# A change to a kernel

A Trainium2 kernel in raw Bass for eight cores. Each change is traced through the code before it is run; then its result is given, and at the end why.

## The inputs

From the reference program:

~~~python
kernel_name = 'mk_seq_preln_d1_jaxref_1024_3f63fe'
def setup_inputs(seed: int = 0):
    np.random.seed(seed)
    _w = jnp.asarray
    def _L0_attn_setup():
        import jax, jax.numpy as jnp
        import numpy as np
        N_HEAD = 16
        HEAD_DIM = 64
        N_LATENTS = N_HEAD // 2
        PAGE_SIZE = 16
        ROPE_THETA = 10000.0
        def _apply_rope(x, theta=ROPE_THETA):
            B, H, T, D = x.shape
            pos = jnp.arange(T, dtype=jnp.float32)
            freqs = 1.0 / theta ** (jnp.arange(0, D, 2, dtype=jnp.float32) / D)
            ang = pos[:, None] * freqs[None, :]
            cos, sin = (jnp.cos(ang), jnp.sin(ang))
            xr = x.reshape(B, H, T, D // 2, 2)
            x0, x1 = (xr[..., 0], xr[..., 1])
            out = jnp.stack([x0 * cos - x1 * sin, x0 * sin + x1 * cos], axis=-1)
            return out.reshape(B, H, T, D)
        key = jax.random.key(seed)
        ks = jax.random.split(key, 9)
        B, T, C, D = (1, 2048, 1024, HEAD_DIM)
        L = N_LATENTS
        x = jax.random.normal(ks[0], (B, T, C), dtype=jnp.float32)
        w = lambda k, shp: jax.random.normal(k, shp, dtype=jnp.float32) * 0.02
        return {'x': x, 'Wq': w(ks[1], (C, C)), 'Wk': w(ks[2], (C, C)), 'Wv': w(ks[3], (C, C)), 'lat_k': jax.random.normal(ks[4], (1, L, D), dtype=jnp.float32) / np.sqrt(D), 'lat_v': jax.random.normal(ks[5], (1, L, D), dtype=jnp.float32) / np.sqrt(D), 'W_lk': w(ks[6], (D, C)), 'W_lv': w(ks[7], (D, C)), 'W_out': w(ks[8], (C, C))}
    _L0_attn_in = _L0_attn_setup()
    def _L0_ffn_setup():
        import jax, jax.numpy as jnp
        import numpy as np
        E = 8
        TOP_K = 2
        D = 1024
        H = 2 * D
        key = jax.random.key(seed)
        k0, k1, k2, k3, k4 = jax.random.split(key, 5)
        scale = 0.02
        x = jax.random.normal(k0, (4, 2048, D), dtype=jnp.float32)
        Wg = jax.random.normal(k1, (D, E), dtype=jnp.float32) * scale
        W1 = jax.random.normal(k2, (E, D, H), dtype=jnp.float32) * scale
        W2 = jax.random.normal(k3, (E, D, H), dtype=jnp.float32) * scale
        W3 = jax.random.normal(k4, (E, H, D), dtype=jnp.float32) * scale
        return {'x': x, 'Wg': Wg, 'W1': W1, 'W2': W2, 'W3': W3}
    _L0_ffn_in = _L0_ffn_setup()
    _d = {
        "L0_attn_x": _L0_attn_in["x"],
        "L0_attn_Wq": _L0_attn_in["Wq"],
        "L0_attn_Wk": _L0_attn_in["Wk"],
        "L0_attn_Wv": _L0_attn_in["Wv"],
        "L0_attn_lat_k": _L0_attn_in["lat_k"],
        "L0_attn_lat_v": _L0_attn_in["lat_v"],
        "L0_attn_W_lk": _L0_attn_in["W_lk"],
        "L0_attn_W_lv": _L0_attn_in["W_lv"],
        "L0_attn_W_out": _L0_attn_in["W_out"],
        "L0_ffn_Wg": _L0_ffn_in["Wg"],
        "L0_ffn_W1": _L0_ffn_in["W1"],
        "L0_ffn_W2": _L0_ffn_in["W2"],
        "L0_ffn_W3": _L0_ffn_in["W3"],
    }
    _x0 = _d["L0_attn_x"]
    _d["L0_attn_x"] = jax.random.normal(jax.random.fold_in(jax.random.key(seed), 1), (2, 8192, 1024), dtype=_x0.dtype)
    del _x0
    return _d
~~~

## The kernel

This version passes the check below. Parts that the changes do not touch are left out, as marked.

~~~python
import numpy as np
import ml_dtypes
import concourse.bass as bass
import concourse.mybir as mybir
from concourse import bacc
from concourse.bass_utils import run_bass_kernel_spmd
F32 = mybir.dt.float32
BF16 = mybir.dt.bfloat16
I32 = mybir.dt.int32
U32 = mybir.dt.uint32
AF = mybir.ActivationFunctionType
ALU = mybir.AluOpType
AX = mybir.AxisListType
B = 2
DM = 1024
NCH = 8
NPAIR = 8
# ... lines 18 to 20 left out
NEXP = 8
NFC = 16
# ... lines 23 to 26 left out
OWN = 2048
NBLK = 16
NTILE = 4
# ... lines 30 to 35 left out
NWR = 14
NPIECE = 24 * NEXP
# ... lines 38 to 51 left out
    kind, i, p, kb = UNITS[u]
    return 0 if kind == "lat" or kb < 16 * i else 128 * ((kb - 16 * i) // 4)
def seg_of(u):
    kind, i, p, kb = UNITS[u]
    return SEGN[i, p, kb // 8]
def reckon():
    job = {}
    def put(item, engine, ns, *after):
        job[item] = (engine, ns, after)
# ... lines 61 to 107 left out
    for i in range(4):
# ... lines 109 to 120 left out
        for a in ts:
            vv(a, 1)
# ... lines 123 to 129 stand in the diff
            io, po, jo = SEGS[s - NKV]
            old = [(("A", NUMBER["key", io, po, 8 * jo + 6]), 0)]
        need = [(("KS", 2 * j + n, p // 2), 3000) for n in range(2)]
        need += [(("VS", 2 * j + n, p // 4), 3000) for n in range(2)]
        put(("SL", s), "SP", 120, *old, *need)
# ... lines 135 to 141 left out
    before = [None, None]
    for u, (kind, i, p, kb) in enumerate(UNITS):
# ... lines 144 to 179 left out
    for b in range(NBLK):
        i, tb = divmod(b, 4)
        put(("XR", b), "SP", 60, *([(("XM", b - 2), 0), (("X2S", b - 2), 4000)] if b >= 2 else [(("NM", 4), 0)]))
        for hf in range(2):
            fill("OP", (b, hf), 1740, ("OE", b, hf), "DVE", 700, (("WO",), 14000),
                 *[((("NM", 8 * i + p)), 120) for p in range(NPAIR)], more=[(("XR", b), land)])
# ... lines 186 to 192 stand in the diff
        fill("RK", (b,), 150, ("PO", b), "DVE", 4500, (("TP", b), 120), more=[(("GE", b), 150)])
        put(("SC", b), "POOL", 2500, (("PO", b), 150))
    last = [((k, a, 3, 1), 0) for a in range(12, 16) for k in ("KP+", "VP+")] + [(("QP+", 3, 3, 1), 0)]
    for n in range(NWR):
        put(("PL", n), "POOL", 1100, *last)
# ... lines 198 to 208 left out
    at = {x: 0.0 for x in job}
# ... lines 210 to 291 left out
def heapq_pop(heap):
    top = heap[0]
    x = heap.pop()
    if heap:
        heap[0] = x
        n = 0
        while True:
# ... lines 299 to 303 left out
            if heap[n][:2] <= heap[m][:2]:
                break
# ... lines 306 to 324 stand in the diff
    order, _, _ = reckon()
    nth = {}
# ... lines 327 to 351 left out
    def inp(name, shape, dt=F32):
        return nc.dram_tensor(name, shape, dt, kind="ExternalInput").ap()
# ... lines 354 to 361 left out
    latk = inp("latk", [64, NLAT])
    latv = inp("latv", [64, 32])
    wg = inp("wg", [128, NCH * NEXP])
    wuvy = inp("wuvy", [NPIECE, 128, 2048])
    ctab = inp("ctab", [128, T], BF16)
# ... lines 367 to 380 stand in the diff
    def sb(name, shape, dt, at=None):
        size = int(np.prod(shape[1:])) * (2 if dt == BF16 else 4)
        size = -(-size // 32) * 32
        off = place[0] if at is None else at
        if at is None:
            place[0] += size
# ... lines 387 to 409 stand in the diff
    st6 = sb("st6", [128, 2, 6], F32)
    st62 = sb("st62", [128, 2, 6], F32)
# ... lines 412 to 421 left out
    eq = sb("eq", [128, 2, 2, NEXP], F32)
    selb = sb("selb", [128, 2, NEXP], BF16)
    dif = sb("dif", [128, 2, 2], F32)
    exg = sb("exg", [128, 2, 1], F32)
# ... lines 426 to 432 stand in the diff
    wx_sb = sb("wx_sb", [128, NCH, DM], BF16)
    wv_sb = sb("wv_sb", [128, NCH, DM], BF16)
    wq_sb = wx_sb
    wo_sb = sb("wo_sb", [128, NCH, DM], BF16)
# ... lines 437 to 444 left out
    xs = sb("xs", [128, 2, DM], F32)
    qsl = sb("qsl", [128, NQS, TT], BF16)
    attnb = sb("attnb", [128, NAT, TT], BF16)
# ... lines 448 to 458 stand in the diff
    latv_sb = sb("latv_sb", [64, 32], BF16, at=x2at + 4160)
    ring = sb("ring", [128, NWR, 16, 128], BF16, at=base)
    at = base + NWR * 4096
    xtm = sb("xtm", [128, NCH, 4, TT], BF16, at=at)
    hat = at + 32768
    hid = sb("hid", [128, NFC, 2, 2, TT], BF16, at=hat)
# ... lines 465 to 472 stand in the diff
        return pF[:, bank_of[x], :]
    def second(x):
# ... lines 475 to 477 left out
    with nc.Block() as blk:
        @blk.sync
        def _(sp):
# ... lines 481 to 486 stand in the diff
                    m = x[1]
                    if m >= 2:
                        sp.wait_ge(S["d_stat"], nth["ST", m - 2])
                    sp.dma_start(out=xs[:, m % 2, :], in_=xr[128 * m:128 * (m + 1), :]).then_inc(S[f"ld_s{m % 2}"], 16)
                elif kind == "CL":
                    a = x[1]
                    if a >= NXB:
                        sp.wait_ge(S["d_k"], nth["KE", a - NXB, 3, 1])
# ... lines 495 to 505 stand in the diff
                    if s >= NKV:
                        io, po, jo = SEGS[s - NKV]
# ... lines 508 to 523 left out
                elif kind == "XR":
                    b = x[1]
                    if b >= 2:
                        sp.wait_ge(S["d_xn"], nth["XM", b - 2])
                        sp.wait_ge(S[f"st_x{b % 2}"], 16 * (b // 2))
                    else:
                        sp.wait_ge(S["d_lv"], 2)
                    sp.dma_start(out=x2[:, b % 2, :], in_=xr[TT * b:TT * b + 128, :]).then_inc(S[f"ld_r{b % 2}"], 16)
# ... lines 532 to 579 stand in the diff
                        a = x[1]
                        if a >= NXB:
# ... lines 582 to 613 left out
                                    in_=vsb[:, n % 2, :, :, :].rearrange("p r k c -> p r (k c)")).then_inc(S[f"st_v{n % 2}"], 16)
                    elif kind == "SC":
# ... lines 616 to 625 stand in the diff
                            g.wait_ge(S["p_q"], 4 * 2 * NTILE)
# ... lines 627 to 648 stand in the diff
                old = bank_before[x]
                if old is None:
# ... lines 651 to 672 left out
                elif kind == "LG":
                    pe.wait_ge(S["d_top"], nth["TP", *key])
# ... lines 675 to 681 stand in the diff
                if begins:
                    bank_free(x)
# ... lines 684 to 812 left out
                elif kind in ("OP", "OP+"):
# ... lines 814 to 816 left out
                    if kind == "OP":
                        pe.wait_ge(S["ld_wo"], 16)
                        pe.wait_ge(S["d_nrm"], nth["NM", 8 * i + 7])
# ... lines 820 to 822 left out
                    if kind == "OP+":
                        m.then_inc(S["p_o"], 1)
                elif kind == "TR":
                    b = x[1]
                    pe.wait_ge(S["d_xn"], nth["XM", b])
# ... lines 828 to 835 left out
                elif kind == "RK":
                    b = x[1]
                    pe.wait_ge(S["d_top"], nth["TP", b])
                    if b:
                        pe.wait_ge(S["d_pos"], nth["PO", b - 1])
                    pe.matmul(fbank(x)[:, 0:NEXP], tri_b, selb[:, b % 2, :], start=True, stop=False)
# ... lines 842 to 847 stand in the diff
                    pe.wait_ge(S["d_xe"], n - 1)
                for kc in range(NCH):
                    m = pe.transpose(ps[2][:, n % 2, :].bitcast(BF16)[:, 128 * kc:128 * (kc + 1)], xrow[:, n % 3, 128 * kc:128 * (kc + 1)], ident_b)
                m.then_inc(S["p_xt"], 1)
            def rows_out(y):
                pe.wait_ge(S["a_ye"], y + 1)
                if y >= 2:
                    pe.wait_ge(S["d_yt"], y - 1)
# ... lines 856 to 858 left out
                m.then_inc(S["p_yt"], 1)
# ... lines 860 to 864 left out
            pe.wait_ge(S["d_m"], 1)
            for e in range(NEXP):
                pe.reg_load(many, mreg[0:1, e:e + 1])
                pe.move_shape([extent], [((one, many), (one, one), (one, one), (one, one))])
                pe.wait_ge(S["d_xe"], 16 * (e + 1))
                for c in range(NFC):
                    piece = 24 * e + c
                    for h in range(2):
                        v = 32 * e + 2 * c + h
                        if h == 0:
                            pe.wait_ge(W[piece % NWR], 16 * (piece // NWR + 1))
                        if e and v == 32 * e:
                            pe.wait_ge(S["a_ye"], 16 * e - 1)
                        elif e and v == 32 * e + 1:
                            rows_out(16 * e - 1)
                            pe.wait_ge(S["d_yt"], 16 * e)
                        if v >= 2:
                            pe.wait_ge(S["a_si"], v - 1)
# ... lines 883 to 887 left out
                        if e and v == 32 * e:
                            pe.wait_ge(S["a_ye"], 16 * e)
                        if v >= 2:
                            pe.wait_ge(S["d_h"], v - 1)
# ... lines 892 to 895 left out
                        m.then_inc(S["p_uv"], 1)
                pe.wait_ge(S["d_h"], 32 * (e + 1))
                for c in range(NCH):
                    piece = 24 * e + 16 + c
                    pe.wait_ge(W[piece % NWR], 16 * (piece // NWR + 1))
                    for h in range(2):
                        y = 16 * e + 2 * c + h
                        if y >= 2:
                            pe.wait_ge(S["a_ye"], y - 1)
# ... lines 905 to 909 left out
                        m.then_inc(S["p_y"], 1)
# ... lines 911 to 916 left out
        def _(a):
# ... lines 918 to 920 left out
            for x in order["ACT"]:
# ... lines 922 to 958 left out
                elif kind == "NR":
                    P = x[1]
                    a.wait_ge(S["p_n"], nth["N", P])
                    if P >= 2:
                        a.wait_ge(S["d_nrm"], nth["NM", P - 2])
# ... lines 964 to 967 left out
                elif kind == "R2":
                    b = x[1]
                    a.wait_ge(S["d_st2"], nth["XN", b])
                    if b >= 2:
                        a.wait_ge(S["d_xn"], nth["XM", b - 2])
# ... lines 973 to 977 left out
                elif kind == "GE":
                    b = x[1]
                    a.wait_ge(S["d_top"], nth["TP", b])
                    a.activation(exg[:, b % 2, :], dif[:, b % 2, 0:1], AF.Exp).then_inc(S["a_gate"], 1)
            a.preload_act_table_set("silu_and_others")
            for e in range(NEXP):
                for v in range(32 * e, 32 * (e + 1)):
                    c, h = divmod(v - 32 * e, 2)
                    a.wait_ge(S["p_uv"], v + 1)
                    a.activation(hid[:, c, h, :, :], ps[2 * (v % 2)][:, :, :], AF.Silu).then_inc(S["a_si"], 1)
                for y in range(16 * e, 16 * (e + 1)):
                    a.wait_ge(S["p_y"], y + 1)
                    if y >= 3:
                        a.wait_ge(S["p_yt"], y - 2)
                    a.copy(ytm[:, y % 3, :, :], ps[y % 2][:, :, :]).then_inc(S["a_ye"], 1)
        @blk.vector
# ... lines 994 to 1000 stand in the diff
                    v.wait_ge(S["p_lk"], 1)
                    v.tensor_copy(lk_sb[:, :, 0:8], fbank(("LK",))[:, 0:64].rearrange("p (r c) -> p r c", c=8)).then_inc(S["d_lk"], 1)
# ... lines 1003 to 1008 left out
                elif kind == "CE":
# ... lines 1010 to 1012 left out
                    v.tensor_tensor(part, part, fbank(("CM", w, hf)).unsqueeze(1).broadcast_to([128, NCH, 512]), ALU.subtract).then_inc(S["d_cm"], 1)
                elif kind == "ST":
# ... lines 1015 to 1021 left out
                    v.bn_stats(st6[:, 1, :], xs[:, m % 2, 512:1024]).then_inc(S["d_x"], 1)
                    done += 1
                    v.wait_ge(S["d_x"], done)
                    v.bn_aggr(mv[:, t % NXB, b, :], st6[:, :, :]).then_inc(S["d_stat"], 1)
                elif kind == "RBE":
# ... lines 1027 to 1030 left out
                    v.tensor_tensor(part, part, fbank(("RB", t)).unsqueeze(1).broadcast_to([128, 2, TT]), ALU.mult).then_inc(S["d_tab"], 1)
                elif kind in ("KE", "QE"):
# ... lines 1033 to 1047 left out
                    if s == 0:
# ... lines 1049 to 1052 left out
                        v.tensor_tensor(d3, got, si, ALU.mult).then_inc(sem, 1)
                    else:
                        v.tensor_tensor(d2, got, si, ALU.mult)
                        v.tensor_tensor(d4, got, co, ALU.mult).then_inc(S["d_x"], 1)
                        done += 1
                        v.wait_ge(S["d_x"], done)
# ... lines 1059 to 1061 left out
                        v.tensor_tensor(rot_sb[:, n % 2, 1, :], tmp[:, 2, :], tmp[:, 3, :], ALU.add).then_inc(sem, 1)
                elif kind == "VE":
# ... lines 1064 to 1069 left out
                    v.tensor_single_scalar(vsb[:, n % 2, :, tb, :], fbank(("VP", t, tb, hf)).rearrange("p (r c) -> p r c", c=128),
                                           rate[:, t % NXB, tb:tb + 1], ALU.mult).then_inc(S["d_v"], 1)
                elif kind == "M":
# ... lines 1073 to 1077 left out
                    v.tensor_tensor(part, part, mask_sb[:, (kb + h) % 4, :].unsqueeze(1).broadcast_to([128, 2, 128]), ALU.mult).then_inc(S["d_mask"], 1)
                elif kind == "AC":
# ... lines 1080 to 1082 left out
                    if P >= 2:
                        v.wait_ge(S["p_n"], nth["N", P - 2])
                        v.wait_ge(S["d_nrm"], nth["NM", P - 2])
                    v.tensor_copy(denb[:, P % 2, :], pA[:, 1, :])
                    v.tensor_copy(avf[:, P % 2, :], pA[:, 0, :]).then_inc(S["d_acc"], 1)
                elif kind == "NM":
# ... lines 1089 to 1091 left out
                    if P >= NAT:
                        io, po = divmod(P - NAT, NPAIR)
                        v.wait_ge(S["p_o"], max(nth["OP+", 4 * io + n, hf] for n in range(4) for hf in range(2)))
                    v.tensor_tensor(attnb[:, P % NAT, :], avf[:, P % 2, :], inv[:, P % 2, :], ALU.mult).then_inc(S["d_nrm"], 1)
                elif kind == "OE":
                    b, hf = x[1:]
                    v.wait_ge(S["p_o"], nth["OP+", b, hf])
                    v.wait_ge(S[f"ld_r{b % 2}"], 16 * (b // 2 + 1))
                    part = x2[:, b % 2, 512 * hf:512 * (hf + 1)]
                    v.tensor_tensor(part, part, fbank(("OP", b, hf)), ALU.add).then_inc(S["d_o"], 1)
                elif kind == "XN":
                    b = x[1]
                    v.wait_ge(S["d_o"], nth["OE", b, 1])
                    if b >= 2:
                        v.wait_ge(S["d_xn"], nth["XM", b - 2])
                    ge(v, S["d_st2"], nth[x] - 1)
                    v.bn_stats(st62[:, 0, :], x2[:, b % 2, 0:512])
                    v.bn_stats(st62[:, 1, :], x2[:, b % 2, 512:1024]).then_inc(S["d_x"], 1)
                    done += 1
                    v.wait_ge(S["d_x"], done)
                    v.bn_aggr(mv2[:, b % 2, :], st62[:, :, :]).then_inc(S["d_st2"], 1)
                elif kind == "XM":
                    b = x[1]
                    v.wait_ge(S["a_rate2"], nth["R2", b])
                    v.wait_ge(S["d_st2"], nth["XN", b])
                    if b >= 2:
                        v.wait_ge(S[f"st_g{b % 2}"], 32 * (b // 2))
                        v.wait_ge(S["p_t"], nth["TR", b - 2])
                    v.tensor_scalar(xn2[:, b % 2, :], x2[:, b % 2, :], mv2[:, b % 2, 0:1], rate2[:, b % 2, 0:1],
                                    ALU.subtract, ALU.mult).then_inc(S["d_xn"], 1)
                elif kind == "TE":
                    b = x[1]
                    v.wait_ge(S["p_t"], nth["TR", b])
                    if b == 0:
                        v.wait_ge(S["st_z"], 16 * 16)
                    else:
                        v.wait_ge(S["p_l"], nth["LG", b - 1])
                    v.tensor_copy(xn2t[:, :, :].rearrange("p c n -> p (c n)"), fbank(("TR", b)).bitcast(BF16)).then_inc(S["d_xt"], 1)
                elif kind == "TP":
                    b = x[1]
                    w = b % 2
                    v.wait_ge(S["p_l"], nth["LG", b])
                    if b >= 2:
                        v.wait_ge(S["d_pos"], nth["PO", b - 2])
                    v.tensor_copy(lgt[:, w, :], fbank(("LG", b))[:, 0:NEXP]).then_inc(S["d_x"], 1)
                    v.wait_ge(S["d_x"], done + 1)
                    v.max(top8[:, w, :], lgt[:, w, :]).then_inc(S["d_x"], 1)
                    v.wait_ge(S["d_x"], done + 2)
                    v.max_index(idx8[:, w, :], top8[:, w, :], lgt[:, w, :])
                    v.tensor_tensor(dif[:, w, 0:1], top8[:, w, 1:2], top8[:, w, 0:1], ALU.subtract).then_inc(S["d_x"], 1)
                    v.wait_ge(S["d_x"], done + 3)
                    v.tensor_copy(idxf[:, w, :], idx8[:, w, 0:2]).then_inc(S["d_x"], 1)
                    v.wait_ge(S["d_x"], done + 4)
                    for r in range(2):
                        m = v.tensor_single_scalar(eq[:, w, r, :], iota8, idxf[:, w, r:r + 1], ALU.is_equal)
                    m.then_inc(S["d_x"], 1)
                    v.wait_ge(S["d_x"], done + 5)
                    done += 5
                    v.tensor_tensor(selb[:, w, :], eq[:, w, 0, :], eq[:, w, 1, :], ALU.add).then_inc(S["d_top"], 1)
                elif kind == "PO":
# ... lines 1152 to 1156 left out
                    ge(v, S["d_pos"], nth[x] - 1)
                    v.tensor_tensor(rk_sb[:, :], fbank(("RK", b))[:, 0:NEXP], e2048, ALU.add)
# ... lines 1159 to 1180 stand in the diff
            v.wait_ge(S["d_x"], done + 1)
            v.tensor_copy(mreg[:, :], cntf[:, :]).then_inc(S["d_x"], 1)
            v.wait_ge(S["d_x"], done + 2)
# ... lines 1184 to 1209 stand in the diff
                for u in range(32 * e, 32 * (e + 1)):
                    c, h = divmod(u - 32 * e, 2)
                    v.wait_ge(S["a_si"], u + 1)
                    part = hid[:, c, h, :, :]
# ... lines 1214 to 1233 stand in the diff
    om = 10000.0 ** (-half.astype(np.float64) / 32.0)
    blocks = []
    for n in range(16):
        own = [q] + [r for r in range(4) if r != q]
        blocks += [4 * n + r for r in own]
# ... lines 1239 to 1246 left out
    cst = np.zeros((128, 5, 128), np.float32)
    cst[:, 0, :] = np.eye(128)
    cst[:, 1, :] = 1.0
    cst[:, 2, :] = (s < t)
# ... lines 1251 to 1261 stand in the diff
    w = np.asarray(w, dtype=np.float32)
    return np.ascontiguousarray(w.reshape(-1, 128, w.shape[1]).transpose(1, 0, 2)).reshape(128, -1)
def make_in_maps(x, Wq, Wk, Wv, lat_k, lat_v, W_lk, W_lv, W_out, Wg, W1, W2, W3):
    col = np.array([(4 * g + j) * 64 + 2 * i + s for g in range(4) for s in range(2) for j in range(4) for i in range(32)])
    pair = np.array([h * 64 + 2 * i + s for h in range(16) for s in range(2) for i in range(32)])
# ... lines 1267 to 1282 left out
    for c in range(8):
        b, q = c // 4, c % 4
        tok, ctab, stab, masks, cst, csf = host_constants(q)
# ... lines 1286 to 1306 left out
~~~

## The check

Each version is built for the chip and then run in the instruction-level simulator with its race detector on. The run must end, and the outputs must be finite and agree with the reference within bounds. A version can fail by a data race, a semaphore race, a deadlock, NaN or inf, wrong values, a read of memory that it has not written, or a refusal by the build. The simulator fills memory that was never written with NaN and refuses most reads of bytes that still belong to an earlier tile.

## Change 1, to the kernel above

~~~diff
--- before.py
+++ after.py
@@ -123,7 +123,6 @@
         for a in ts:
             kq(a, 3)
         qq(i, 3)
-    put(("ZF",), "SP", 1000, (("SL", 1), 0))
     for s, (i, p, j) in enumerate(SEGS):
         old = []
         if s >= NKV:
@@ -186,7 +185,8 @@
         put(("XN", b), "DVE", 1700, (("OE", b, 1), 0))
         put(("X2S", b), "SP", 60, (("OE", b, 1), 150))
         put(("R2", b), "ACT", 600, (("XN", b), 150))
-        put(("XM", b), "DVE", 800, (("R2", b), 150), *([(("SC", b - 2), 5000)] if b >= 2 else []))
+        put(("XM", b), "DVE", 800, (("R2", b), 150), *([(("XB", b - 2), 4000)] if b >= 2 else []))
+        put(("XB", b), "SP", 60, (("XM", b), 150))
         fill("TR", (b,), 480, ("TE", b), "DVE", 800, (("XM", b), 120))
         fill("LG", (b,), 450, ("TP", b), "DVE", 2500, (("TE", b), 120))
         put(("GE", b), "ACT", 250, (("TP", b), 150))
@@ -306,19 +306,20 @@
             heap[n], heap[m] = heap[m], heap[n]
             n = m
     return top
+LAST = [0, 4, 8, 12] + [n for n in range(16) if n % 4]
 def ge(eng, sem, value):
     if value > 0:
         eng.wait_ge(sem, value)
 SEMS = (
     "ld_c ld_l ld_w0 ld_w1 ld_w2 ld_wo ld_q0 ld_q1 ld_q2 ld_q3 ld_q4 ld_q5 ld_s0 ld_s1 ld_r0 ld_r1 "
     "ld_x0 ld_x1 ld_x2 ld_x3 ld_t0 ld_t1 ld_t2 ld_t3 ld_kv0 ld_kv1 ld_kv2 ld_kv3 ld_kv4 "
-    "st_k0 st_k1 st_v0 st_v1 st_z st_x0 st_x1 st_g0 st_g1 "
+    "st_k0 st_k1 st_v0 st_v1 st_z st_x0 st_x1 st_g0 st_g1 st_l ld_li "
     "g_ms "
     "p_lk p_lv p_cm p_rb p_k p_q p_v p_s p_a p_n p_o p_t p_l p_r p_ct "
     "a_rate a_v a_exp a_inv a_rate2 a_gate a_x "
     "d_lk d_lv d_cm d_stat d_tab d_k d_q d_v d_mask d_acc d_nrm d_o d_st2 d_xn d_xt d_top d_pos d_m d_x "
-    "ld_g0 ld_g1 ld_g2 st_y p_xt p_uv p_y p_yt a_si a_ye d_xe d_h d_yt "
-    "ld_a0 ld_a1 g_y0 g_y1 d_sum st_o0 st_o1 "
+    "p_ix d_ix ld_g0 ld_g1 ld_g2 p_xt p_uv p_y p_yt a_si a_ye d_xe d_h d_yt "
+    "ld_a0 ld_a1 ld_a2 ld_f d_sum st_a0 st_a1 st_a2 st_f "
 )
 def build_nc():
     nc = bacc.Bacc("TRN2", target_bir_lowering=False, dynamic_dma_scratch_size=8192)
@@ -367,14 +368,13 @@
     stab = inp("stab", [128, T], BF16)
     masks = inp("masks", [128, 4, 128], BF16)
     cst = inp("cst", [128, 5, 128], BF16)
-    csf = inp("csf", [128, 160])
+    csf = inp("csf", [128, 176])
     y_out = nc.dram_tensor("y_out", [OWN, DM], F32, kind="ExternalOutput").ap()
     k_scr = nc.dram_tensor("k_scr", [DM, T], BF16).ap()
     q_scr = nc.dram_tensor("q_scr", [DM, OWN], BF16).ap()
     v_scr = nc.dram_tensor("v_scr", [NPAIR, 128, T], BF16).ap()
-    x2_scr = nc.dram_tensor("x2_scr", [OWN, DM], F32).ap()
-    g_scr = nc.dram_tensor("g_scr", [NEXP * OWN, DM], BF16).ap()
-    y_scr = nc.dram_tensor("y_scr", [NEXP * OWN, DM], BF16).ap()
+    xn_scr = nc.dram_tensor("xn_scr", [OWN, DM], BF16).ap()
+    lists = nc.dram_tensor("lists", [NEXP * OWN, 2], F32).ap()
     S = {name: nc.alloc_semaphore(name) for name in SEMS.split()}
     W = [nc.alloc_semaphore(f"ld_p{n}") for n in range(NWR)]
     place = [8320]
@@ -387,23 +387,20 @@
         assert off + size <= 229344, (name, off + size)
         return nc.alloc_sbuf_tensor_at(name, shape, dt, offset=off)
     cst_sb = sb("cst_sb", [128, 5, 128], BF16)
-    csf_sb = sb("csf_sb", [128, 160], F32)
-    mask_sb = sb("mask_sb", [128, 4, 128], BF16)
+    csf_sb = sb("csf_sb", [128, 176], F32)
     ident_b, ones_b, tri_b, sel_b = (cst_sb[:, n, :] for n in range(4))
     lat1 = cst_sb[:, 4, :]
     ident_f = csf_sb[:, 0:128]
     iota8 = csf_sb[:, 128:136]
     e2048 = csf_sb[:, 136:144]
     eps_t = csf_sb[:, 144:145]
-    mean_b = sb("mean_b", [128, 128], BF16)
+    own_tok = csf_sb[:, 145:161]
     wg_sb = sb("wg_sb", [128, NCH, NEXP], BF16)
-    lk_sb = sb("lk_sb", [128, NPAIR, 32], BF16)
-    lv_sb = sb("lv_sb", [128, NPAIR, 128], BF16)
     posl = sb("posl", [128, NBLK, 2], I32)
-    posg = sb("posg", [128, NBLK, 2], I32)
-    ypos = sb("ypos", [128, NBLK, 2], I32)
-    yt1 = sb("yt1", [128, NBLK, 2], I32)
-    gate = sb("gate", [128, NBLK, 2], F32)
+    lst = sb("lst", [128, NBLK, 2, 2], F32)
+    gone_at = place[0]
+    gone = sb("gone", [128, 128, 2], F32)
+    gout = sb("gout", [128, 4, NEXP, 4], F32)
     selsum = sb("selsum", [128, NEXP], BF16)
     cntf = sb("cntf", [128, NEXP], F32)
     mreg = sb("mreg", [128, NEXP], I32)
@@ -426,7 +423,8 @@
     rk_sb = sb("rk_sb", [128, NEXP], F32)
     rkm = sb("rkm", [128, 2, NEXP], F32)
     posf = sb("posf", [128, 2], F32)
-    ptmp = sb("ptmp", [128, 2, 2], I32)
+    tin = sb("tin", [128, NEXP, 16], I32, at=gone_at)
+    tout = sb("tout", [128, 4, NEXP, 4], I32, at=gone_at + 512)
     base = place[0]
     xb = sb("xb", [128, NXB, NCH, TT], BF16)
     wk_sb = sb("wk_sb", [128, NCH, DM], BF16)
@@ -448,11 +446,14 @@
     avf = sb("avf", [128, 2, TT], F32)
     denb = sb("denb", [128, 2, TT], BF16)
     inv = sb("inv", [128, 2, TT], F32)
+    mask_sb = sb("mask_sb", [128, 4, 128], BF16)
+    mean_b = sb("mean_b", [128, 128], BF16)
+    lk_sb = sb("lk_sb", [128, NPAIR, 32], BF16)
+    lv_sb = sb("lv_sb", [128, NPAIR, 128], BF16)
     x2at = place[0]
     x2 = sb("x2", [128, 2, DM], F32)
     xn2 = sb("xn2", [128, 2, DM], BF16)
     xn2t = sb("xn2t", [128, NCH, 128], BF16)
-    zero = xn2t
     wlk_sb = sb("wlk_sb", [64, DM], BF16, at=x2at)
     wlv_sb = sb("wlv_sb", [64, DM], BF16, at=x2at + 2048)
     latk_sb = sb("latk_sb", [64, NLAT], BF16, at=x2at + 4096)
@@ -465,8 +466,13 @@
     ytm = sb("ytm", [128, 3, 2, TT], BF16, at=hat + 65536)
     ytok = sb("ytok", [128, 16, DM], BF16, at=hat + 65536 + 6144)
     xrow = sb("xrow", [128, 3, DM], BF16, at=hat + 65536 + 6144 + 32768)
-    yg = sb("yg", [128, 2, 2, DM], BF16, at=hat)
-    acc = sb("acc", [128, 2, DM], F32, at=hat + 8192)
+    acc = sb("acc", [128, 3, DM], F32, at=hat + 65536 + 6144 + 32768 + 6144)
+    accx = sb("accx", [128, 8, DM], F32, at=at)
+    accr = sb("accr", [128, NWR, DM], F32, at=base)
+    last_acc = [accx[:, n, :] for n in range(8)]
+    last_acc += [accr[:, (NPIECE - 14 + n) % NWR, :] for n in range(6)] + [acc[:, 0, :], acc[:, 1, :]]
+    lin = sb("lin", [128, 128, 2], F32, at=hat + 65536)
+    lout = sb("lout", [32, 512, 2], F32, at=hat + 65536 + 1024)
     ps = [nc.alloc_psum_tensor(f"ps{n}", [128, 2, 512], F32) for n in range(4)]
     pS, pA, pF = ps[0:2], ps[2], ps[3]
     def fbank(x):
@@ -481,6 +487,8 @@
             sp.dma_start(out=cst_sb[:, :, :], in_=cst[:, :, :]).then_inc(S["ld_c"], 16)
             sp.dma_start(out=csf_sb[:, :], in_=csf[:, :]).then_inc(S["ld_c"], 16)
             sp.dma_start(out=mask_sb[:, :, :], in_=masks[:, :, :]).then_inc(S["ld_c"], 16)
+            sp.wait_ge(S["g_ms"], 6)
+            sp.dma_start(out=lists[:, :].rearrange("(p n) c -> p (n c)", p=128), in_=gone[:, :, :].rearrange("p n c -> p (n c)")).then_inc(S["st_z"], 16)
             for x in order["SP"]:
                 kind = x[0]
                 if kind == "XS":
@@ -495,11 +503,6 @@
                         sp.wait_ge(S["d_q"], nth["QE", (a - NXB) // 4, 3, 1])
                     for n, tab in enumerate((ctab, stab)):
                         sp.dma_start(out=ctb[:, a % NXB, n, :], in_=tab[:, TT * a:TT * (a + 1)]).then_inc(S[f"ld_t{a % NXB}"], 16)
-                elif kind == "ZF":
-                    sp.wait_ge(S["g_ms"], 5)
-                    for n in range(16):
-                        sp.dma_start(out=g_scr[1024 * n:1024 * (n + 1), :].rearrange("(p a) c -> p a c", p=128),
-                                     in_=zero[:, :, :].rearrange("p a b -> p (a b)").unsqueeze(1).broadcast_to([128, 8, DM])).then_inc(S["st_z"], 16)
                 elif kind == "SL":
                     s = x[1]
                     i, p, j = SEGS[s]
@@ -532,48 +535,30 @@
                 elif kind == "X2S":
                     b = x[1]
                     sp.wait_ge(S["d_o"], nth["OE", b, 1])
-                    sp.dma_start(out=x2_scr[128 * b:128 * (b + 1), :], in_=x2[:, b % 2, :]).then_inc(S[f"st_x{b % 2}"], 16)
+                    sp.dma_start(out=y_out[128 * b:128 * (b + 1), :], in_=x2[:, b % 2, :]).then_inc(S[f"st_x{b % 2}"], 16)
+                elif kind == "XB":
+                    b = x[1]
+                    sp.wait_ge(S["d_xn"], nth["XM", b])
+                    sp.dma_start(out=xn_scr[128 * b:128 * (b + 1), :], in_=xn2[:, b % 2, :]).then_inc(S[f"st_g{b % 2}"], 16)
+            sp.wait_ge(S["st_l"], 32 * NBLK)
+            sp.dma_start(out=lin[:, :, :], in_=lists[:, :].rearrange("(t r) c -> t r c", r=128)).then_inc(S["ld_li"], 16)
+            sp.dma_start(out=lout[:, :, :], in_=lists[:, :].rearrange("(t r) c -> t r c", r=512)).then_inc(S["ld_li"], 16)
             for n in range(2):
-                sp.wait_ge(S[f"st_g{n}"], 32 * 8)
                 sp.wait_ge(S[f"st_x{n}"], 16 * 8)
-            for e in range(NEXP + 1):
-                for t in range(16):
-                    n = 16 * e + t
-                    if e < NEXP and (t < 3 or e == 0):
-                        if n >= 3:
-                            sp.wait_ge(S["p_xt"], n - 2)
-                        sp.dma_start(out=xrow[:, n % 3, :], in_=g_scr[128 * n:128 * (n + 1), :]).then_inc(S[f"ld_g{n % 3}"], 16)
-                if e and e < NEXP:
-                    for t in range(3, 16):
-                        n = 16 * e + t
-                        sp.wait_ge(S["p_xt"], n - 2)
-                        sp.dma_start(out=xrow[:, n % 3, :], in_=g_scr[128 * n:128 * (n + 1), :]).then_inc(S[f"ld_g{n % 3}"], 16)
-                if e:
-                    sp.wait_ge(S["d_yt"], 16 * e)
-                    sp.dma_start(out=y_scr[OWN * (e - 1):OWN * e, :].rearrange("(a p) c -> p a c", p=128),
-                                 in_=ytok[:, :, :]).then_inc(S["st_y"], 16)
-            for n in range(NBLK):
-                if n >= 2:
-                    sp.wait_ge(S[f"st_o{n % 2}"], 16 * (n // 2))
-                else:
-                    sp.wait_ge(S["p_y"], 16 * NEXP)
-                sp.dma_start(out=acc[:, n % 2, :], in_=x2_scr[128 * n:128 * (n + 1), :]).then_inc(S[f"ld_a{n % 2}"], 16)
-                if n:
-                    sp.wait_ge(S["d_sum"], 2 * n)
-                    sp.dma_start(out=y_out[128 * (n - 1):128 * n, :], in_=acc[:, (n - 1) % 2, :]).then_inc(S[f"st_o{(n - 1) % 2}"], 16)
-            sp.wait_ge(S["d_sum"], 2 * NBLK)
-            sp.dma_start(out=y_out[128 * (NBLK - 1):, :], in_=acc[:, 1, :]).then_inc(S["st_o1"], 16)
-            for n in range(2):
-                sp.wait_ge(S[f"st_o{n}"], 16 * 8)
+            for n in range(3):
+                sp.wait_ge(S[f"st_a{n}"], 16 * len(range(n, 16 * (NEXP - 1), 3)))
+            sp.wait_ge(S["st_f"], 16 * 16)
         @blk.gpsimd
         def _(g):
             g.memset(mean_b[:, :], 1.0 / DM).then_inc(S["g_ms"], 1)
             g.memset(lk_sb[:, :, :], 0.0).then_inc(S["g_ms"], 1)
             g.memset(lv_sb[:, :, :], 0.0).then_inc(S["g_ms"], 1)
             g.memset(selsum[:, :], 0.0).then_inc(S["g_ms"], 1)
-            g.memset(zero[:, :, :], 0.0).then_inc(S["g_ms"], 1)
-            with g.register("top") as bound:
+            g.memset(gone[:, :, 0], 2.0 * OWN).then_inc(S["g_ms"], 1)
+            g.memset(gone[:, :, 1], 0.0).then_inc(S["g_ms"], 1)
+            with g.register("top") as bound, g.register("own") as own:
                 g.reg_mov(bound, NEXP * OWN - 1)
+                g.reg_mov(own, OWN - 1)
                 for x in order["POOL"]:
                     kind = x[0]
                     if kind == "XL":
@@ -616,10 +601,10 @@
                         b = x[1]
                         g.wait_ge(S["d_pos"], nth["PO", b])
                         if b == 0:
-                            g.wait_ge(S["st_z"], 16 * 16)
+                            g.wait_ge(S["st_z"], 16)
                         for r in range(2):
-                            g.indirect_dma_start(g_scr[:, :], bass.IndirectOffsetOnAxis(posg[:, b, r:r + 1], 0), xn2[:, b % 2, :], None,
-                                                 bounds_check=bound, oob_is_err=False).then_inc(S[f"st_g{b % 2}"], 16)
+                            g.indirect_dma_start(lists[:, :], bass.IndirectOffsetOnAxis(posl[:, b, r:r + 1], 0), lst[:, b, r, :], None,
+                                                 bounds_check=bound, oob_is_err=False).then_inc(S["st_l"], 16)
                     elif kind == "PL":
                         if x[1] == 0:
                             g.wait_ge(S["p_k"], 4 * 2 * NXT)
@@ -627,22 +612,80 @@
                             g.wait_ge(S["p_v"], 4 * 2 * NXT)
                         n = x[1]
                         g.dma_start(out=ring[:, n, :, :].rearrange("p c n -> p (c n)"), in_=wuvy[n, :, :]).then_inc(W[n], 16)
-                for n in range(NWR, NPIECE):
-                    m = n - NWR
-                    e, c = divmod(m, 24)
+                def piece(n):
+                    e, c = divmod(n - NWR, 24)
+                    if n >= NPIECE:
+                        return
                     if c < 16:
                         g.wait_ge(S["p_uv"], 32 * e + 2 * c + 2)
                     else:
                         g.wait_ge(S["p_y"], 16 * e + 2 * (c - 16) + 2)
                     g.dma_start(out=ring[:, n % NWR, :, :].rearrange("p c n -> p (c n)"), in_=wuvy[n, :, :]).then_inc(W[n % NWR], 16)
-                g.wait_ge(S["st_y"], 16 * NEXP)
-                g.wait_ge(S["d_m"], 3)
-                for n in range(NBLK):
-                    if n >= 2:
-                        g.wait_ge(S["d_sum"], 2 * (n - 1))
-                    for r in range(2):
-                        g.indirect_dma_start(yg[:, n % 2, r, :], None, y_scr[:, :], bass.IndirectOffsetOnAxis(ypos[:, n, r:r + 1], 0),
-                                             bounds_check=bound, oob_is_err=False).then_inc(S[f"g_y{n % 2}"], 16)
+                def rows_of(n):
+                    if n >= 3:
+                        g.wait_ge(S["p_xt"], n - 2)
+                    g.indirect_dma_start(xrow[:, n % 3, :], None, xn_scr[:, :], bass.IndirectOffsetOnAxis(tin[:, n // 16, n % 16:n % 16 + 1], 0),
+                                         bounds_check=own, oob_is_err=False).then_inc(S[f"ld_g{n % 3}"], 16)
+                def sums_done(e):
+                    for k in range(3):
+                        ge(g, S[f"st_a{k}"], 16 * len(range(k, 16 * e + 16, 3)))
+                def take(e, n):
+                    m = 16 * e + n
+                    if n == 0:
+                        sums_done(e - 1)
+                    elif m >= 3:
+                        g.wait_ge(S[f"st_a{m % 3}"], 16 * (m // 3))
+                    if e == NEXP - 1:
+                        g.indirect_dma_start(last_acc[n], None, y_out[:, :], bass.IndirectOffsetOnAxis(tout[:, n // 4, e, n % 4:n % 4 + 1], 0),
+                                             bounds_check=own, oob_is_err=False).then_inc(S["ld_f"], 16)
+                    else:
+                        g.indirect_dma_start(acc[:, m % 3, :], None, y_out[:, :], bass.IndirectOffsetOnAxis(tout[:, n // 4, e, n % 4:n % 4 + 1], 0),
+                                             bounds_check=own, oob_is_err=False).then_inc(S[f"ld_a{m % 3}"], 16)
+                def give(e, n):
+                    m = 16 * e + n
+                    if e == NEXP - 1:
+                        g.wait_ge(S["d_sum"], 16 * e + LAST.index(n) + 1)
+                        g.indirect_dma_start(y_out[:, :], bass.IndirectOffsetOnAxis(tout[:, n // 4, e, n % 4:n % 4 + 1], 0), last_acc[n], None,
+                                             bounds_check=own, oob_is_err=False).then_inc(S["st_f"], 16)
+                    else:
+                        g.wait_ge(S["d_sum"], m + 1)
+                        g.indirect_dma_start(y_out[:, :], bass.IndirectOffsetOnAxis(tout[:, n // 4, e, n % 4:n % 4 + 1], 0), acc[:, m % 3, :], None,
+                                             bounds_check=own, oob_is_err=False).then_inc(S[f"st_a{m % 3}"], 16)
+                for n in range(2):
+                    g.wait_ge(S[f"st_g{n}"], 16 * 8)
+                    g.wait_ge(S[f"st_x{n}"], 16 * 8)
+                g.wait_ge(S["d_nrm"], NTILE * NPAIR)
+                g.wait_ge(S["p_o"], 2 * NBLK)
+                g.memset(xrow[:, :, :], 0.0).then_inc(S["g_ms"], 1)
+                g.wait_ge(S["g_ms"], 7)
+                g.wait_ge(S["d_ix"], 3)
+                for n in range(16):
+                    rows_of(n)
+                for e in range(NEXP):
+                    for c in range(NFC):
+                        piece(24 * e + c + NWR)
+                        if e:
+                            if c == 0:
+                                g.wait_ge(S["d_yt"], 16 * e)
+                            take(e - 1, c)
+                            if c >= 2:
+                                give(e - 1, c - 2)
+                    if e:
+                        give(e - 1, 14)
+                        give(e - 1, 15)
+                    if e + 1 < NEXP:
+                        for t in range(3):
+                            rows_of(16 * (e + 1) + t)
+                        for c in range(NCH):
+                            piece(24 * e + 16 + c + NWR)
+                            for t in (2 * c + 3, 2 * c + 4):
+                                if t < 16:
+                                    rows_of(16 * (e + 1) + t)
+                g.wait_ge(S["p_uv"], 32 * NEXP)
+                for n in range(16):
+                    take(NEXP - 1, n)
+                for n in LAST:
+                    give(NEXP - 1, n)
         @blk.tensor
         def _(pe):
             def bank_free(x):
@@ -675,7 +718,7 @@
                 elif kind == "RK":
                     pe.wait_ge(S["d_pos"], nth["PO", *key])
             pe.wait_ge(S["ld_c"], 48)
-            pe.wait_ge(S["g_ms"], 5)
+            pe.wait_ge(S["g_ms"], 6)
             for x in order["PE"]:
                 kind = x[0]
                 begins = x in bank_of
@@ -842,6 +885,13 @@
                     pe.matmul(fbank(x)[:, 0:NEXP], ones_b, selsum[:, :], start=False, stop=True).then_inc(S["p_r"], 1)
             pe.wait_ge(S["d_pos"], NBLK)
             pe.matmul(pF[:, 0, 0:NEXP], ones_b, selsum[:, :]).then_inc(S["p_ct"], 1)
+            pe.wait_ge(S["ld_li"], 32)
+            pe.matmul(pF[:, 1, 0:128], lin[:, :, 0], ident_f)
+            for c in range(2):
+                for n in range(4):
+                    m = pe.matmul(pF[:, 1, 128 + 128 * c + 32 * n:160 + 128 * c + 32 * n],
+                                  lout[:, :, :].rearrange("t (i j) c -> t c j i", j=4)[:, c, n, :], ident_f[0:32, 0:32])
+            m.then_inc(S["p_ix"], 1)
             def rows_in(n):
                 pe.wait_ge(S[f"ld_g{n % 3}"], 16 * (n // 3 + 1))
                 if n >= 2:
@@ -994,7 +1044,9 @@
         def _(v):
             done = 0
             v.wait_ge(S["ld_c"], 48)
-            v.wait_ge(S["g_ms"], 5)
+            v.wait_ge(S["g_ms"], 6)
+            for r in range(2):
+                v.tensor_copy(lst[:, :, r, 0], own_tok)
             for x in order["DVE"]:
                 kind = x[0]
                 if kind == "LKE":
@@ -1159,22 +1211,14 @@
                     v.tensor_tensor(selsum[:, :], selsum[:, :], selb[:, w, :], ALU.add)
                     v.tensor_single_scalar(dif[:, w, 1:2], exg[:, w, :], 1.0, ALU.add).then_inc(S["d_x"], 1)
                     v.wait_ge(S["d_x"], done + 1)
-                    v.reciprocal(gate[:, b, 0:1], dif[:, w, 1:2])
+                    v.reciprocal(lst[:, b, 0, 1:2], dif[:, w, 1:2])
                     v.tensor_tensor(rkm[:, :, :], eq[:, w, :, :], rk_sb[:, :].unsqueeze(1).broadcast_to([128, 2, NEXP]), ALU.mult).then_inc(S["d_x"], 1)
                     v.wait_ge(S["d_x"], done + 2)
-                    v.tensor_tensor(gate[:, b, 1:2], gate[:, b, 0:1], exg[:, w, :], ALU.mult)
+                    v.tensor_tensor(lst[:, b, 1, 1:2], lst[:, b, 0, 1:2], exg[:, w, :], ALU.mult)
                     v.reduce_sum(posf[:, :], rkm[:, :, :], AX.X).then_inc(S["d_x"], 1)
                     v.wait_ge(S["d_x"], done + 3)
-                    v.tensor_copy(posl[:, b, :], posf[:, :]).then_inc(S["d_x"], 1)
-                    v.wait_ge(S["d_x"], done + 4)
-                    v.tensor_scalar(ptmp[:, 0, :], posl[:, b, :], 3, 5, ALU.bitwise_and, ALU.logical_shift_left)
-                    v.tensor_scalar(ptmp[:, 1, :], posl[:, b, :], 2, 31, ALU.logical_shift_right, ALU.bitwise_and)
-                    v.tensor_scalar(posg[:, b, :], posl[:, b, :], 7, 7, ALU.logical_shift_right, ALU.logical_shift_left).then_inc(S["d_x"], 1)
-                    v.wait_ge(S["d_x"], done + 5)
-                    v.tensor_tensor(posg[:, b, :], posg[:, b, :], ptmp[:, 0, :], ALU.bitwise_or).then_inc(S["d_x"], 1)
-                    v.wait_ge(S["d_x"], done + 6)
-                    done += 6
-                    v.tensor_tensor(posg[:, b, :], posg[:, b, :], ptmp[:, 1, :], ALU.bitwise_or).then_inc(S["d_pos"], 1)
+                    done += 3
+                    v.tensor_copy(posl[:, b, :], posf[:, :]).then_inc(S["d_pos"], 1)
             v.wait_ge(S["p_ct"], 1)
             v.wait_ge(S["d_pos"], NBLK)
             v.tensor_single_scalar(cntf[:, :], pF[:, 0, 0:NEXP], 3.0, ALU.add).then_inc(S["d_x"], 1)
@@ -1184,26 +1228,33 @@
             v.tensor_single_scalar(mreg[:, :], mreg[:, :], 2, ALU.logical_shift_right).then_inc(S["d_x"], 1)
             v.wait_ge(S["d_x"], done + 3)
             v.tensor_single_scalar(mreg[:, :], mreg[:, :], 1, ALU.max).then_inc(S["d_m"], 1)
-            v.tensor_scalar(ypos[:, :, :], posl[:, :, :], 11, 11, ALU.logical_shift_right, ALU.logical_shift_left)
-            v.tensor_scalar(yt1[:, :, :], posl[:, :, :], 3, 9, ALU.bitwise_and, ALU.logical_shift_left).then_inc(S["d_x"], 1)
-            v.wait_ge(S["d_x"], done + 4)
-            v.tensor_tensor(ypos[:, :, :], ypos[:, :, :], yt1[:, :, :], ALU.bitwise_or).then_inc(S["d_m"], 1)
-            v.wait_ge(S["d_m"], 2)
-            v.tensor_scalar(yt1[:, :, :], posl[:, :, :], 2, 511, ALU.logical_shift_right, ALU.bitwise_and).then_inc(S["d_x"], 1)
-            v.wait_ge(S["d_x"], done + 5)
-            v.tensor_tensor(ypos[:, :, :], ypos[:, :, :], yt1[:, :, :], ALU.bitwise_or).then_inc(S["d_m"], 1)
+            v.wait_ge(S["p_ix"], 1)
+            v.wait_ge(S["st_z"], 16)
+            v.tensor_copy(tin[:, :, :].rearrange("p e t -> p (e t)"), pF[:, 1, 0:128]).then_inc(S["d_ix"], 1)
+            v.tensor_copy(tout[:, :, :, :].rearrange("p q e j -> p (q e j)"), pF[:, 1, 128:256]).then_inc(S["d_ix"], 1)
+            v.tensor_copy(gout[:, :, :, :].rearrange("p q e j -> p (q e j)"), pF[:, 1, 256:384]).then_inc(S["d_ix"], 1)
             def rows_in(n):
                 t = n % 16
                 v.wait_ge(S["p_xt"], n + 1)
                 v.tensor_copy(xtm[:, :, :, 32 * t:32 * (t + 1)],
-                              ps[2][:, n % 2, :].bitcast(BF16).rearrange("p (c j i) -> p c j i", c=NCH, j=4)).then_inc(S["d_xe"], 1)
+                              ps[2][:, n % 2, :].bitcast(BF16).rearrange("p (c i j) -> p c j i", c=NCH, j=4)).then_inc(S["d_xe"], 1)
             def rows_out(y):
                 c, h = divmod(y % 16, 2)
                 v.wait_ge(S["p_yt"], y + 1)
                 if y % 16 == 0 and y:
-                    v.wait_ge(S["st_y"], y)
+                    v.wait_ge(S["d_sum"], y)
                 v.tensor_copy(ytok[:, 8 * h:8 * (h + 1), 128 * c:128 * (c + 1)],
                               ps[3][:, y % 2, :].bitcast(BF16).rearrange("p (n c) -> p n c", c=128)).then_inc(S["d_yt"], 1)
+            def add(e, n):
+                m = 16 * e + n
+                if e == NEXP - 1:
+                    v.wait_ge(S["ld_f"], 16 * 16)
+                    to = last_acc[n]
+                else:
+                    v.wait_ge(S[f"ld_a{m % 3}"], 16 * (m // 3 + 1))
+                    to = acc[:, m % 3, :]
+                v.wait_ge(S["d_yt"], 16 * e + (15 if n < 8 else 16))
+                v.scalar_tensor_tensor(to, ytok[:, n, :], gout[:, n // 4, e, n % 4:n % 4 + 1], to, ALU.mult, ALU.add).then_inc(S["d_sum"], 1)
             for n in range(16):
                 rows_in(n)
             for e in range(NEXP):
@@ -1214,20 +1265,19 @@
                     v.tensor_tensor(part, part, ps[2 * (u % 2) + 1][:, :, :], ALU.mult).then_inc(S["d_h"], 1)
                     if e and u == 32 * e:
                         rows_out(16 * e - 1)
+                    if e and h and c:
+                        add(e - 1, c - 1)
+                if e:
+                    add(e - 1, 15)
                 for y in range(16 * e, 16 * (e + 1)):
                     if e + 1 < NEXP:
                         rows_in(y + 16)
                     if y % 16:
                         rows_out(y - 1)
+            add(NEXP - 1, LAST[0])
             rows_out(16 * NEXP - 1)
-            for n in range(NBLK):
-                v.wait_ge(S[f"g_y{n % 2}"], 32 * (n // 2 + 1))
-                v.wait_ge(S[f"ld_a{n % 2}"], 16 * (n // 2 + 1))
-                for r in range(2):
-                    v.scalar_tensor_tensor(acc[:, n % 2, :], yg[:, n % 2, r, :], gate[:, n, r:r + 1], acc[:, n % 2, :],
-                                           ALU.mult, ALU.add).then_inc(S["d_sum"], 1)
-                    if r == 0:
-                        v.wait_ge(S["d_sum"], 2 * n + 1)
+            for n in LAST[1:]:
+                add(NEXP - 1, n)
     return nc
 def host_constants(q):
     half = np.arange(32)
@@ -1251,11 +1301,12 @@
     for r in range(4):
         cst[32 * r, 3, 64 * (r // 2):64 * (r // 2) + 64] = 1.0
         cst[32 * r:32 * r + NLAT, 4, 32 * r:32 * r + 32] = 1.0
-    csf = np.zeros((128, 160), np.float32)
+    csf = np.zeros((128, 176), np.float32)
     csf[:, 0:128] = np.eye(128)
     csf[:, 128:136] = np.arange(8)[None, :]
     csf[:, 136:144] = OWN * np.arange(8)[None, :]
     csf[:, 144] = EPS
+    csf[:, 145:161] = 128 * np.arange(16)[None, :] + np.arange(128)[:, None]
     bf = ml_dtypes.bfloat16
     return tok, ctab, stab, masks.astype(bf), cst.astype(bf), csf
 def by_partition(w):
~~~

### Trace

1. Hunks in order.
 - `ZF` goes. `XB` (SP) is added, and `XM` now depends on it.
 - `LAST` and the semaphores `st_l`, `ld_li`, `p_ix`, `d_ix`, `st_a0..2`, `ld_a2`, `ld_f`, `st_f` are added.
 - `csf` grows to 176 columns. `g_scr`, `y_scr` and `x2_scr` give way to `xn_scr` and `lists`, and the sums live in `y_out`.
 - SBUF gains `lst`, `gone`, `gout`, `tin`/`tout` (over `gone`), `acc` with 3 slots, `accx` over `xtm`, `accr` over `ring`, and `lin`/`lout` over `ytm`.
 - SP initialises `lists`, stores x2 and xn2, and reloads the lists.
 - Pool scatters list rows, gathers `xrow`, and runs `take`/`give` on `y_out`.
 - PE turns the lists into `pF[:, 1]`.
 - DVE writes `lst`, `tin`, `tout`, `gout`, and runs `add`.

2. Space. From 8320: cst 1280, csf 704, wg 128, posl 128, lst 256, gone 1024, gout 512, three small tiles 96, st6/st62 128, eq to exg 224, rk to posf 128. That is 12928 plus the tiles in the ten omitted lines. `acc` ends at base + 57344 + 32768 + 65536 + 6144 + 32768 + 6144 + 12288 = base + 212992, so as far as `acc` goes base may be up to 16352. As far as `acc` goes the hidden small tiles have 3424 bytes. They are statistics-sized, and nothing printed exceeds the limit. `lout` ends 5120 bytes into `ytm`'s 6144.

3. List start-up. Pool memsets both columns of `gone` and raises `g_ms` to 6. SP waits 6 and writes `lists` (`st_z` 16). The scatter of b = 0 waits `st_z`. DVE waits `st_z` before it overwrites `gone` through `tin`/`tout`. Closed. `own_tok` is written by the host in columns 145 to 160, and DVE waits `ld_c` 48 before reading it. `posl` and `lst` are complete when `d_pos` rises on DVE's last instruction of `PO`.

4. List reload. SP waits `st_l` for 32·16, the total of all scatters, so no partial count can be mistaken. Block 15's scatter comes after `PO` 15, hence after the attention work in `ytm`'s bytes. PE waits `ld_li` 32, also a total. `pF` bank 1 is rewritten after `d_pos` 16, and DVE reads bank 0 meanwhile, a different bank. Each `start` clears bits, not data, and nothing accumulates. Closed.

5. Index maps. `lin[:, :, 0]` against the identity gives out[r, t], where t = 16e + tile, matching `tin`. The three list operands are fp32 matmuls over 128 or 32 partitions. For `lout`, column 32j + t with t = 4e + q matches `tout[:, j, e, q]`, which is read as `tout[:, n // 4, e, n % 4]`. Partition i stands for position 512q + 4i + j. `rows_in` reads `(c i j)` into `c j i`, so column 32t + i of part j is position 128t + 4i + j. Both agree: column k = 128q + i is position 4k + j. No wrong mapping.

6. `xrow` gathers. Indices beyond a list are 4096 against bound 2047 and are skipped; `xrow` is zeroed first, with `g_ms` 7 awaited. `rows_of(n)` waits `p_xt >= n - 2`, so the slot's previous reader is done. Skipped rows of `acc` keep old bytes. Whether every such byte was written earlier depends on omitted tile lines. The matching `give` skips the same rows, so those values do not reach `y_out`. It remains a minor open risk.

7. Pool loop for a middle expert, e = 3. At c = 0 Pool waits `d_yt` 48, which DVE reaches after u = 96; PE already has its pieces there. `take(2, c)` precedes DVE's `add(2, c)` at u = 96 + 2(c+1) + 1. `give(2, c-2)` waits `d_sum` 32 + c - 1, produced at u = 96 + 2(c-1) + 1, already allowed by `p_uv`. `give(2, 15)` waits `d_sum` 48 from `add(2, 15)`, which stands before DVE's y loop. No cycle. Down-projection pieces 88 to 95 were issued at c = 2 to 9. `rows_of` t = 2c+3 and 2c+4 come at least one step ahead of their use. Closed.

8. Accumulator slots, experts 0 to 6. `take` waits `st_a{m % 3} >= 16 * (m // 3)`. For m = 3: one give of m = 0, value 16, met. For m = 50 (e = 3, n = 2): slot 2, value 16·16, gives of m = 2, 5, …, 47 are 16, met; that last one belongs to `e = 2` and was issued. For n = 0, `sums_done(e - 1)` waits for all earlier gives, so no gather reads a row that a previous expert is still writing. For m = 111 (n = 15 of e = 6): slot 0, value 16·37, gives m = 0 to 108 number 37, met.

9. Last expert, e = 7. Question: does the slot wait still count correctly, since `give` now increments `S["st_f"]` and not `st_a`? In `take` the branch
`elif m >= 3: g.wait_ge(S[f"st_a{m % 3}"], 16 * (m // 3))`
stands before the test `if e == NEXP - 1` and covers e = 7 too. Totals that `st_a` can ever reach come from m = 0 to 111: slot 0 has 38 (0 to 111), 608; slot 1 has 37 (1 to 109), 592; slot 2 has 37 (2 to 110), 592.
 - n = 0, m = 112: `sums_done(6)` waits 608, 592, 592. Met.
 - n = 1, m = 113: slot 2, 113 // 3 = 37, 592. Met.
 - n = 2, m = 114: slot 0, 38, 608. Met.
 - n = 3, m = 115: slot 1, 115 // 3 = 38, 608. Available 592. Not met.
 The 38th increment of `st_a1` would be the give of m = 112, but `give(7, 0)` increments `st_f`, and it is also issued only after all sixteen takes. No other printed line increments `st_a1`. SP's closing wait, `16 * len(range(n, 16 * (NEXP - 1), 3))`, confirms the total of 592.

10. Consequence. Pool stops in `take(7, 3)`. `ld_f` reaches 48 at most, while DVE's `add(7, 0)` waits 256. DVE therefore never reaches `rows_out(127)`, and SP waits forever for `st_f` 256. The stop does not depend on timing.

11. Remaining places. `accr` slots (178 + n) % 14 = 10, 11, 12, 13, 0, 1 held pieces 178 to 183, which are up-projection pieces freed by `p_uv` 256. `accx` covers `xtm`, also free at `p_uv` 256. `LAST` orders n = 0 first, needing only `d_yt` 127, which precedes `rows_out(127)`. Those accesses are safe.

12. Weighing. The open matter of skipped `acc` rows is possible only and rests on omitted allocations. The wait for 608 on `st_a1`, whose increments end at 592, is certain on every schedule. The forecast is a hang in the last expert's gathers.

Verdict before the run: it deadlocks (chance of passing: 3 in 100).

### Result

The version deadlocked.

~~~text
DeadlockException: Deadlock detected!
simulate(): machine quiescent with 6 timeline(s) still parked — deadlock:
  Core 0: DVE is stuck at I-42275 (TensorCopy, kernel.py:1181): st_z (Sem133) is 16 and must be >= 256. Everything found on this core that adds to it has run; SP I-128 (DMACopy, kernel.py:491) is the last in program order.
  Core 0: PE is stuck at I-6067 (EventSemaphore, just before kernel.py:877): d_xt (Sem177) is 0 and must be >= 1. DVE I-42275 (TensorCopy, kernel.py:1181) would add 1, but DVE is stuck at it; 15 more instructions would add to it.
  Core 0: ACT is stuck at I-36546 (EventSemaphore, just before kernel.py:1024): d_st2 (Sem175) is 1 and must be >= 2. DVE I-42281 (BNStatsAggregate, kernel.py:1164) would add 1, but comes 4 instructions after I-42275, where DVE is stuck; 14 more instructions would add to it.
  Core 0: SP is stuck at I-424 (EventSemaphore, just before kernel.py:534): d_xn (Sem176) is 1 and must be >= 2. DVE I-42301 (TensorScalarPtr, kernel.py:1172) would add 1, but comes 16 instructions after I-42275, where DVE is stuck; 14 more instructions would add to it.
  Core 0: PL is stuck at I-1768 (EventSemaphore, just before kernel.py:606): d_pos (Sem179) is 0 and must be >= 1. DVE I-42325 (TensorCopy, kernel.py:1221) would add 1, but comes 31 instructions after I-42275, where DVE is stuck; 15 more instructions would add to it.
~~~

## Trying a fix

The DVE line reports `st_z` at 16 against 256. `TE` for b = 0 still waits `16 * 16`, sized for the sixteen DMAs of `ZF`. The change leaves one `lists` DMA, adding 16. PE, ACT, SP and Pool wait for later DVE work. The repair can match the wait to its remaining increments; 16 does so here.

The same slip stands twice more. `XM` waits `32 * (b // 2)` on `st_g`, but one `XB` now adds 16 where two scatters added 32: b = 2 needs 32 and gets 16. In `take`, m = 115 needs 608 on `st_a1`; gives 1 to 109 supply 592, as step 9 found, because the last gives raise `st_f`. `sums_done(6)` already frees all slots, so expert 7 needs no slot wait.

~~~diff
--- before.py
+++ after.py
@@ -634,5 +634,5 @@
                     if n == 0:
                         sums_done(e - 1)
-                    elif m >= 3:
+                    elif e < NEXP - 1 and m >= 3:
                         g.wait_ge(S[f"st_a{m % 3}"], 16 * (m // 3))
                     if e == NEXP - 1:
@@ -1168,5 +1168,5 @@
                     v.wait_ge(S["d_st2"], nth["XN", b])
                     if b >= 2:
-                        v.wait_ge(S[f"st_g{b % 2}"], 32 * (b // 2))
+                        v.wait_ge(S[f"st_g{b % 2}"], 16 * (b // 2))
                         v.wait_ge(S["p_t"], nth["TR", b - 2])
                     v.tensor_scalar(xn2[:, b % 2, :], x2[:, b % 2, :], mv2[:, b % 2, 0:1], rate2[:, b % 2, 0:1],
@@ -1176,5 +1176,5 @@
                     v.wait_ge(S["p_t"], nth["TR", b])
                     if b == 0:
-                        v.wait_ge(S["st_z"], 16 * 16)
+                        v.wait_ge(S["st_z"], 16)
                     else:
                         v.wait_ge(S["p_l"], nth["LG", b - 1])
~~~

All three waits become reachable. `st_z` still covers the list initialisation, each `st_g` wait covers the `XB` of b - 2, and `sums_done(6)` covers every `acc` slot before the last gathers. No space or increment changes. The remaining risk is a fault behind the early hang: unwritten `acc` rows that `add` reads after skipped gathers, or an overlap with omitted tiles. The printed orders and totals otherwise close, so a pass is likelier than not. Chance of passing: 72 in 100.

The patched version passed the check.

The run confirms that the three edits together let the check pass; it was not run on a chip. None was tested alone. The patch makes the `st_z` and `st_g` waits reachable, but it removes the slot wait for expert 7, so "All three waits become reachable" is not exact. The patch cures the fault and gives up no part of the change. `TE`'s wait for 16 is now spare order: `SC` 0 and the write of `tin` have their own `st_z` waits, and `zero` no longer lies in `xn2t`. Dropping that branch is another place to mend.

## Why change 1 failed

The rule that decides the case is in the code: a wait above the sum of all increments never passes. Before the change the wait in `TE` protected `zero`, an alias of `xn2t`, from being overwritten while the fill still read it. The same rule covers the `st_a1` wait. The `st_g` wait at b = 2 fails by a wider form of it: the eight `XB` stores of even b raise `st_g0` to 128 in all, but only `XB` 0 can run before `XM` 2, since each later one on that semaphore waits for an `XM` that comes no earlier, so 32 is never reached. A chip would hang too; the Trainium skill's page on debugging hangs lists unsatisfiable semaphore waits as a cause.

The trace in hindsight. The trace's forecast was right, but by a wrong cause: it blamed step 9's `st_a1` wait. Its sums (608 wanted, 592 available) recount correctly, and the patched version removes that wait for the last expert, so it is likely a real later hang (not run alone).
Step 10 is false: "Pool stops in `take(7, 3)`". Pool stops in `SC` 0, waiting for `d_pos` 1. DVE stops in `TE` 0 and never reaches `add(7, 0)`, and SP stops waiting for `d_xn` 2, not for `st_f` 256.
Step 3 listed the `st_z` waits of Pool and the later DVE one but missed the one in `TE`, though that line is printed, so its "Closed" is false. No step checked `XM`'s `st_g` count.
Step 12 ranks the 608 wait first and forecasts a hang in the last expert's gathers. That forecast is false as to the place: the `st_z` wait is reached earlier and blocks first.
Step 6's doubt about skipped `acc` rows is settled for the simulator by the patched version, which passed.

To carry over. When a change removes or re-sizes a semaphore's incrementers, list every remaining wait on that semaphore, unchanged lines included, and compare each value with the new total and with what can have run before it.
